# A change to a kernel

A Trainium2 kernel in Tile. Each change is traced through the code before it is run; then its result is given, and at the end why.

## The inputs

From the reference program:

~~~python
kernel_name = 'mk_gnn_resnorm_d1_gnn_r16_4ca5b6'
~~~

The reference program's inputs, by name, type and shape:

~~~text
x: float32 [3125, 768]
src: int32 [53125]
dst: int32 [53125]
edge_type_3: int32 [53125]
L0_gnn_W1: float32 [3, 768, 768]
L0_gnn_q1: float32 [768, 4]
L0_gnn_k1: float32 [768, 4]
L0_gnn_b1: float32 [768]
L0_gnn_W2: float32 [3, 768, 768]
L0_gnn_q2: float32 [768, 1]
L0_gnn_k2: float32 [768, 1]
L0_gnn_b2: float32 [768]
~~~

## The kernel

This version passes the check below. Parts that the changes do not touch are left out, as marked.

~~~python
from contextlib import ExitStack
import concourse.bass as bass
import concourse.tile as tile
from concourse import mybir
from concourse._compat import with_exitstack
from concourse.masks import make_identity
F32 = mybir.dt.float32
F32R = mybir.dt.float32r
F16 = mybir.dt.float16
BF = mybir.dt.bfloat16
I32 = mybir.dt.int32
AF = mybir.ActivationFunctionType
ALU = mybir.AluOpType
AX = mybir.AxisListType
ENG = mybir.EngineType
PSUM = bass.MemoryType.PSUM
DRAM = bass.MemoryType.DRAM
P = 128
NEG_SLOPE = 0.2
EPS = 1e-16
LN_EPS = 1e-5
BIG = float(2**100)
NOWHERE = 1 << 13
GRP = 8
def _index(ap):
    return bass.IndirectOffsetOnAxis(ap=ap, axis=0)
SL = 17
CAP = SL * P
SLF = 14
FRONT = 256
# ... lines 31 to 37 stand in the diff
    tc: tile.TileContext,
    x: bass.AP,
    src: bass.AP,
    dst: bass.AP,
    etype: bass.AP,
    layers,
    out: bass.AP,
):
    nc = tc.nc
    N, D = x.shape
    R = layers[0]["W"].shape[0]
    E = src.shape[0]
    NB = (N + P - 1) // P
    NP = NB * P
    DT = D // P
    HALF = D // 2
    l1, l2 = layers
    H1 = l1["H"]
    F1 = D // H1
    EP = 125
    ET = E // EP
    assert EP * ET == E and D % P == 0 and H1 == 4 and l2["H"] == 1 and R == 3
    RW = D + 4
    HW = RW // 2
    CW = F1 + 1
    LL = FRONT + E + BACK
    NK = (NB - 1) * SL + SLF
    V, S, G, T = nc.vector, nc.scalar, nc.gpsimd, nc.tensor
    OOB = float(1 << 20)
    dram = ctx.enter_context(tc.tile_pool(name="fdram", bufs=1, space=DRAM))
    keep = ctx.enter_context(tc.tile_pool(name="keep", bufs=1))
    first_rows = {0: 0, 1: 1, 2: 2}
    ed_d = dram.tile([4, LL], F32, name="ed_d")
    dr_d = dram.tile([1, LL], BF, name="dr_d")
    tab1 = dram.tile([NP * R, RW], F32, name="ftab1")
    tab2 = dram.tile([(N + P) * R, RW], F32, name="ftab2")
    kt1 = dram.tile([NP * R, 4], F32, name="kt1")
    xb_d = dram.tile([NP + P, D], F32, name="xb_d")
    q1_d = dram.tile([NP + P, H1 * R * 3], BF, name="q1_d")
    w2_d = dram.tile([R * DT * P, 2 * D], F32, name="w2_d")
    ident = keep.tile([P, P], F32, name="fident")
    make_identity(nc, ident)
    row = keep.tile([P, P], F32, name="frow")
    G.iota(row, pattern=[[1, P]], base=0, channel_multiplier=0, allow_small_or_imprecise_dtypes=True)
    col = keep.tile([P, 1], F32, name="fcol")
    G.iota(col, pattern=[[0, 1]], base=0, channel_multiplier=1, allow_small_or_imprecise_dtypes=True)
    rel3 = keep.tile([P, R, 3], F32, name="rel3")
    for r in range(R):
        V.memset(rel3[:, r, :], float(r))
    starts = keep.tile([1, 3, 32], I32, name="starts")
    V.memset(starts, 0)
    n_all = keep.tile([P, NB + 1], F32, name="n_all")
    V.memset(n_all, 0.0)
    s_all = keep.tile([P, NB + 1], F32, name="s_all")
    V.memset(s_all, 0.0)
    cols = keep.tile([P, NB + 1], F32, name="cols")
    V.tensor_copy(cols[:, 0:1], col)
# ... lines 95 to 99 left out
    dl = keep.tile([P, NB, SL + 1], F32, name="fdl")
    rel = keep.tile([P, NB, SL], F32, name="rel")
    pall = keep.tile([P, NB, SL, H1], F32, name="pall")
    q2s = keep.tile([P, NB, R, 3], BF, name="q2s")
# ... lines 104 to 112 left out
    class Buffers:
# ... lines 114 to 118 left out
        def __getitem__(self, key):
            t = share[self.at[key]]
            return t if key[0] == "row" else t[:, :D]
# ... lines 122 to 124 left out
        def free(self, *key):
            self.spare.append(self.at.pop(key))
            self.go()
        def go(self):
            while self.waiting and self.spare:
                key = self.waiting.pop(0)
                self.at[key] = self.spare.pop(0)
# ... lines 132 to 139 left out
    def prepare(work, bank, wide, half):
# ... lines 141 to 147 left out
        padb = work.tile([P, BACK // P], BF, name="padb")
# ... lines 149 to 159 left out
        V.tensor_scalar(dB, di, BIG, None, op0=ALU.mult)
# ... lines 161 to 167 left out
        V.scalar_tensor_tensor(rx, si, float(R), ti, op0=ALU.mult, op1=ALU.add)
# ... lines 169 to 191 left out
        V.tensor_tensor(junk, dB, win[:, P:ET + P], op=ALU.is_equal)
# ... lines 193 to 201 left out
        T.matmul(pc[:1, :2], ones, cnt, start=True, stop=True)
        V.tensor_copy(bad, pc[:1, :2])
        yield
    def transposes(psum, blocks):
        pts = []
        for i in range(DT // 2):
            pt = psum.tile([P, 2, 2 * P], F32, name=f"pt{i}", bufs=2)
            for f in range(2):
                for c, a in enumerate(blocks):
                    T.transpose(pt[:, f, c * P:(c + 1) * P], a[:, (2 * i + f) * P:(2 * i + f + 1) * P], ident)
            pts.append(pt)
        return pts
    def split_parts(work, pts, w, name="t"):
        parts = []
        for i, pt in enumerate(pts):
            H, L = (work.tile([P, 2, w if name != "t" else 2 * P], F32R, name=f"{name}{s}{i}",
                              bufs=2 if name == "t" else 1) for s in "HL")
            S.copy(H[:, :, :w], pt[:, :, :w])
# ... lines 220 to 222 left out
    def times(to, a, parts):
        w = to.shape[-1]
        n = 0
        for i, hl in enumerate(parts):
            for t in hl:
                for f in range(2):
                    T.matmul(to, a[:, 2 * i + f, :], t[:, f, :w], start=(n == 0), stop=(n == 2 * DT - 1))
                    n += 1
    def weights_kq(buf, work, psum, bank, wk, kqs, wH, wL, nodes, more):
# ... lines 232 to 241 left out
        def turn(m):
            raw = [buf["W", 2 * m + c] for c in range(2)]
            pts = transposes(psum, raw)
            for c in range(2):
                i = 2 * m + c
                S.copy(wH[:, i, :D], raw[c])
# ... lines 248 to 250 left out
        def product(m, parts):
# ... lines 252 to 255 left out
            S.copy(sm[:16], pk[:16, :2 * P])
            return r, t, sm
        def place(r, t, sm):
            pb = bank[:, 2 * P:]
            for c in range(2):
                T.transpose(pb[:, c * 16:(c + 1) * 16], sm[:16, c * P:(c + 1) * P], ident[:16, :16])
# ... lines 262 to 270 left out
        for m in range(M + 2):
# ... lines 272 to 274 left out
            if 0 <= m - 1 < M:
                prod[m - 1] = product(m - 1, got.pop(m - 1))
            if 0 <= m - 2 < M:
                place(*prod.pop(m - 2))
            more(1)
    def nodes_kq(buf, pre, work, psum, bank, wk, kqs, wH, wL, qq, more, edges_ready):
# ... lines 281 to 283 left out
        def turn(m):
# ... lines 285 to 288 left out
            if m > 1:
                place(m - 2, prod.pop(m - 2))
            return split_parts(work, pts, nb * P, "t" if m else "t0")
        def product(m, parts):
# ... lines 293 to 296 left out
            S.copy(sm[:48, :w], pk[:48])
            return sm
        def place(m, sm):
# ... lines 300 to 303 left out
            for c in range(nb):
                T.transpose(pb[:, c * 48:(c + 1) * 48], sm[:48, c * P:(c + 1) * P], ident[:48, :48])
            g = work.tile([P, 2, 48], F32, name="g48", bufs=2)
            S.copy(g[:, :nb], pb[:, :48 * nb].rearrange("p (c k) -> p c k", c=nb))
# ... lines 308 to 316 left out
        def first(i):
            g, i = divmod(i, 3)
            r, c = divmod(g, 2)
            if i == 0 and c == 0:
                buf.want("row", r)
# ... lines 322 to 324 left out
            for t in (2 * i, 2 * i + 1):
                for n, (a, w) in enumerate(((tH, wH), (tH, wL), (tL, wH))):
                    T.matmul(po[g][:, :HALF], a[:, t % 2, :], w[:, r * DT + t, c * HALF:(c + 1) * HALF],
# ... lines 328 to 330 left out
            o = buf["row", r]
            if c == 0:
                G.memset(o.rearrange("p (h f) -> p h f", h=H1)[:, :, F1:CW], 1.0)
            S.copy(o.rearrange("p (h f) -> p h f", h=H1)[:, 2 * c:2 * c + 2, :F1],
                   po.pop(g)[:, :HALF].rearrange("p (h f) -> p h f", h=2))
            if c == 1:
                nc.scalar.dma_start(tab1[:P * R, :].rearrange("(p r) f -> p r f", r=R)[:, r, :], o)
                buf.free("row", r)
# ... lines 339 to 352 left out
        for m in range(1, NCH + 2):
            if m >= NCH:
                place(m - 2, prod.pop(m - 2))
# ... lines 356 to 365 left out
    def base(b):
        return SLF + (b - 1) * SL if b else 0
    def slots(b):
        return SL if b else SLF
    def slot(k):
        return divmod(k - SLF + SL, SL) if k >= SLF else (0, k)
    ends = {base(b) + slots(b) - 1 for b in range(NB)}
# ... lines 373 to 394 left out
    def a_load(pre, b):
        s = a_st[b] = {}
        r0 = start(b, regs)
        s["T"] = pre.tile([3 * (SL + 1), P], F32, name="T", bufs=2)
        nc.sync.dma_start(s["T"], at(ed_d, 0, 0, [[LL, 3], [P, SL + 1], [1, P]], r0))
    def a_load2(work, b):
        s = a_st[b]
        r0 = start(b, regs)
        s["sT"] = work.tile([P, CAP], BF, name="sT", bufs=2)
        nc.sync.dma_start(s["sT"], at(dr_d, 0, 0, [[0, P], [1, CAP]], r0))
        s["q"] = work.tile([P, H1 * R * 3], BF, name="q1", bufs=2)
# ... lines 406 to 412 left out
    def second_weights(r, wH, wL):
        i = slice(r * DT, (r + 1) * DT)
        w = w2_d[r * DT * P:(r + 1) * DT * P, :].rearrange("(i p) (s c f) -> p s i c f", p=P, s=2, c=2)
        for c in range(2):
            for s, o in ((0, wH), (1, wL)):
                nc.scalar.dma_start(o.bitcast(F32)[:, i, c * HW:c * HW + HALF], w[:, s, :, c])
                yield
        V.tensor_copy(wH[:, i, HALF:HW], wkq2[:, i])
        V.tensor_sub(wL[:, i, HALF:HW], wkq2[:, i], wH[:, i, HALF:HW].bitcast(F32))
    def phase1(pre, work, psum, wH, wL, qq):
# ... lines 423 to 429 left out
        st = a_st
# ... lines 431 to 436 left out
        def a_index(b):
# ... lines 438 to 440 left out
            T.transpose(pT[:, :n], s["T"], ident[:n, :n])
        def a_index2(b):
            pT = st[b]["pi"]
            c = SL + 1
            V.tensor_scalar(dl[:, b, :], pT[:, c:2 * c], 1.0 / BIG, n_all[:, b:b + 1], op0=ALU.mult,
                            op1=ALU.subtract)
            inv = work.tile([P, SL], F32, name="inv", bufs=2)
            V.tensor_scalar(inv, dl[:, b, :SL], float(P), OOB, op0=ALU.is_ge, op1=ALU.mult)
# ... lines 449 to 455 left out
        def a_next(b):
            s = st[b]
            pT = s["pi"]
            T.matmul(pT[:, 64:65], ident[0:1, 0:1].to_broadcast([1, P]), dl[0:1, b, slots(b):slots(b) + 1],
# ... lines 460 to 466 left out
            V.tensor_scalar(junk, dl[:, b, :SL], own, 0.0, op0=ALU.is_lt, op1=ALU.add, accum_out=s["cnt"])
        def a_next2(b):
            s = st[b]
            pT = s["pi"]
            T.matmul(pT[:, 66:67], rel3[:, 1, 0:1].to_broadcast([P, P]), s["cnt"], start=True, stop=True)
# ... lines 472 to 488 left out
        def a_q(b):
            s = st[b]
            V.tensor_scalar(s["sT"], s["sT"], cols[:, b:b + 1], None, op0=ALU.is_equal)
            s["oh"] = work.tile([P, SL, R * 3], F32, name="oh", bufs=2)
            V.tensor_tensor(s["oh"], rel[:, b, :, None].to_broadcast([P, SL, R * 3]),
                            rel3.rearrange("p r s -> p (r s)")[:, None, :].to_broadcast([P, SL, R * 3]),
                            op=ALU.is_equal)
        def a_q2(b):
# ... lines 497 to 500 left out
            for j in range(SL):
                T.matmul(pq[:, j // hs, (j % hs) * nq:(j % hs + 1) * nq], s["sT"][:, j * P:(j + 1) * P],
                         s["q"], start=True, stop=True)
            s["pq"] = pq
        def a_q3(b):
# ... lines 506 to 510 left out
            for c in range(2):
                n = min(hs, SL - c * hs)
                V.tensor_tensor(tq[:, c * hs:c * hs + n],
                                pq[:, c, :n * nq].rearrange("p (j h k) -> p j h k", j=n, h=H1),
                                s["oh"][:, c * hs:c * hs + n, None, :].to_broadcast([P, n, H1, R * 3]), op=ALU.mult)
            s["qe"] = work.tile([P, SL, H1], F32, name="qe", bufs=2)
            V.tensor_reduce(s["qe"], tq, AX.X, ALU.add)
        def a_alpha(b):
# ... lines 519 to 522 left out
            V.scalar_tensor_tensor(s["al"][:, 1:SL + 1, :], a, NEG_SLOPE, a, op0=ALU.mult, op1=ALU.max)
        def a_max(b):
            s = st[b]
            pa = psum.tile([P, 512], F32, name="pa", bufs=1)
            for c in range(3):
                T.transpose(pa[:H1 * SL, c * P:(c + 1) * P],
                            s["al"].rearrange("p j h -> p (j h)")[:, c * H1:(c + SL) * H1], ident)
            s["pa"] = pa
        def a_scan(b):
            s = st[b]
            pa, f = s["pa"], s["f"]
            F, B = (share[i][:H1 * SL, b % 2 * HW:b % 2 * HW + n] for i, n in ((7, 3 * P), (8, 2 * P)))
# ... lines 535 to 539 left out
            S.activation(s["e"], s["e"], AF.Exp)
        def a_back(b):
            s = st[b]
            T.transpose(s["pa"][:, 3 * P:3 * P + H1 * SL], s["e"], ident[:H1 * SL, :H1 * SL])
        def a_put(b):
            V.tensor_copy(pall[:, b].rearrange("p j h -> p (j h)"), st.pop(b)["pa"][:, 3 * P:3 * P + H1 * SL])
# ... lines 546 to 549 left out
        def d_turn(b):
            xr = xs.pop(b)
            xt[b] = work.tile([P, 2, DT, P], F32R, **spare.get(b, dict(name="xT", bufs=2)))
            pt = psum.tile([P, 2, 512], F32, name="px", bufs=1)
            for t in range(DT):
                T.transpose(pt[:, t // 3, (t % 3) * P:(t % 3 + 1) * P], xr[:, t * P:(t + 1) * P], ident)
            p3 = pt[:, :, :3 * P]
            st["x", b] = xr, p3
        def d_split(b):
            xr, p3 = st.pop(("x", b))
            xT = xt[b].rearrange("p s (c t) n -> p s c (t n)", c=2)
            S.copy(xT[:, 0], p3)
# ... lines 562 to 565 left out
        def d_group(n, b, r, c):
# ... lines 567 to 570 left out
            for t in range(DT):
                i = r * DT + t
                sl = slice(c * HALF, (c + 1) * HALF)
                for s, w in ((0, wH), (0, wL), (1, wH)):
                    m = T.matmul(po[:, :HALF], xT[:, s, t, :], w[:, i, sl], start=(n == 0), stop=(n == 3 * DT - 1))
                    if n % 6 == 0:
                        tc.add_manual_dep(m.ins, gathered[g, (3 * k + n // 6) * slots(g) // 18].name, behind,
# ... lines 578 to 581 left out
        def d_row(b, r, c):
            po = st.pop(("po", b, r, c))
# ... lines 584 to 587 left out
            S.copy(to, po[:, :HALF].rearrange("p (h f) -> p h f", h=2))
# ... lines 589 to 602 left out
        def w_split(i):
            w = w2.pop(i)
            hl = work.tile([P, 2, D], F32R, name="w2hl", bufs=1)
            S.copy(hl[:, 0, :], w)
            V.tensor_sub(hl[:, 1, :], w, hl[:, 0, :].bitcast(F32))
            for s in range(2):
                j = work.tile([P, D], BF, name="w2j", bufs=1)
                V.scalar_tensor_tensor(j, w, 1.0, kq2[:, s, :], op0=ALU.mult, op1=ALU.mult,
# ... lines 611 to 619 left out
        q1s = work.tile([P, NB, H1 * R, 3], BF, name="q1s", bufs=1)
        split3([q1s[:, :, :, i] for i in range(3)], qq.rearrange("p b h r -> p b (h r)"), work, [P, NB, H1 * R])
        nc.sync.dma_start(q1_d[:NP, :].rearrange("(b p) k -> p b k", p=P), q1s.rearrange("p b k s -> p b (k s)"))
        nc.sync.dma_start(q1_d[NP:, :], als[0].rearrange("p j h -> p (j h)")[:, :H1 * R * 3 // 2].bitcast(BF))
# ... lines 624 to 628 left out
        def a_gathers(b):
            for j in range(slots(b)):
# ... lines 631 to 656 left out
        for n in range(max(ev) + 1):
# ... lines 658 to 673 left out
            if 9 <= m < 25:
                next(w2s, None)
# ... lines 676 to 684 left out
    def phase2(work, psum, wH, wL):
# ... lines 686 to 688 left out
        gs = share
        NG = len(gs)
# ... lines 691 to 694 left out
        st = {}
        blk = {}
        order = range(NB)
        ends2 = ends
        def gather(k):
            b, j = slot(k)
            gather_rows(gs[k % NG], tab1, b, j)
        def whole(k):
            return k < 8 and k % 2 == 1
        def high(k):
            b, j = slot(k)
            g = gs[k % NG]
            if whole(k):
                sel = work.tile([P, H1, P], F32, name="L", bufs=3)
                for h in range(H1):
                    V.tensor_scalar(sel[:, h], row, dl[:, b, j:j + 1], pall[:, b, j, h:h + 1],
                                    op0=ALU.is_equal, op1=ALU.mult)
                st[k] = sel
                return
            H = work.tile([P, RW], F32R, name="H", bufs=4)
            for h in range(H1):
                c = slice(h * CW, (h + 1) * CW)
                S.activation(H[:, c], g[:, c], AF.Copy, scale=pall[:, b, j, h:h + 1])
            sel = work.tile([P, P], F32R, name="sel", bufs=4)
            (V if k % 3 == 0 else G).tensor_scalar(sel, row, dl[:, b, j:j + 1], None, op0=ALU.is_equal)
            st[k] = [sel, H]
        def low(k):
            if whole(k):
                return
            b, j = slot(k)
            g = gs[k % NG]
            H = st[k][1]
            L = work.tile([P, RW], F32R, name="L", bufs=3)
            for h in range(H1):
                c = slice(h * CW, (h + 1) * CW)
                V.scalar_tensor_tensor(L[:, c], g[:, c], pall[:, b, j, h:h + 1], H[:, c].bitcast(F32),
                                       op0=ALU.mult, op1=ALU.subtract)
            st[k].append(L)
        def sums(k):
            b, j = slot(k)
            if j == 0:
                blk[b] = {"acc": psum.tile([P, 2, 512], F32, name="acc", bufs=2)}
            acc = blk[b]["acc"]
            if whole(k):
                sel = st.pop(k)
                for h in range(H1):
                    c = slice(h % 2 * CW, (h % 2 + 1) * CW)
                    T.matmul(acc[:, h // 2, c], sel[:, h], gs[k % NG][:, h * CW:(h + 1) * CW], start=False,
                             stop=(k in ends2), skip_group_check=True)
                return
            sel, H, L = st.pop(k)
            for i, a in enumerate((H, L)):
                for c in range(2):
                    T.matmul(acc[:, c, :HW], sel, a[:, c * HW:(c + 1) * HW], start=(j == 0 and i == 0),
                             stop=(k in ends2 and i == 1), skip_group_check=True)
        def e_y(b):
            s = blk[b]
            acc = s["acc"][:, :, :HW].rearrange("p c (h f) -> p c h f", h=2)
            rz = work.tile([P, 2, 2], F32, name="rz", bufs=2)
            V.tensor_scalar(rz, acc[:, :, :, F1], EPS, None, op0=ALU.add)
            V.reciprocal(rz, rz)
            y = s["y"] = work.tile([P, D], F32, name="y", bufs=1)
            for h in range(H1):
                f = slice(h * F1, (h + 1) * F1)
                V.scalar_tensor_tensor(y[:, f], acc[:, h // 2, h % 2, :F1], rz[:, h // 2, h % 2:h % 2 + 1],
                                       bias1[:, f], op0=ALU.mult, op1=ALU.add)
        def e_x(b):
            s = blk[b]
            s["ey"] = work.tile([P, D], F32, name="ey", bufs=1)
            S.activation(s["ey"], s["y"], AF.Exp)
        def e_h(b):
            s = blk[b]
            V.tensor_scalar(s["ey"], s["ey"], 1.0, -1.0, op0=ALU.min, op1=ALU.add)
            V.scalar_tensor_tensor(s["ey"], s["y"], 0.0, s["ey"], op0=ALU.max, op1=ALU.add)
        def e_t(b):
            s = blk[b]
            pt = psum.tile([P, 2, 512], F32, name="pt", bufs=1)
            s["hT"] = work.tile([P, 2, DT, P], F32R, name="hT", bufs=2)
            for t in range(DT):
                T.transpose(pt[:, t // 3, (t % 3) * P:(t % 3 + 1) * P], s["ey"][:, t * P:(t + 1) * P], ident)
            s["pt"] = pt
        def e_s(b):
            s = blk[b]
            p3 = s["pt"][:, :, :3 * P]
            hT = s["hT"].rearrange("p s (c t) n -> p s c (t n)", c=2)
            S.copy(hT[:, 0], p3)
        def e_s2(b):
            s = blk[b]
# ... lines 783 to 785 left out
        def d_part(b, r, c, i):
            s = blk[b]
# ... lines 788 to 790 left out
            wd = HW if c == 0 else HALF
            sl = slice(c * HW, c * HW + wd)
            for t in (2 * i, 2 * i + 1):
                for n, (k, w) in enumerate(((0, wH), (0, wL), (1, wH))):
                    T.matmul(po[:, :wd], hT[:, k, t, :], w[:, r * DT + t, sl], start=(t == 0 and n == 0),
                             stop=(t == DT - 1 and n == 2))
        def d_row(b, r, c):
            s = blk[b]
            wd = HW if c == 0 else HALF
            po = s["po", r, c]
            o = s["o"] = rows[(b * R + r) % 3] if c == 0 else s["o"]
            S.copy(o[:, c * HW:c * HW + wd], po[:, :wd])
            if c == 0:
                if r == 0:
                    s["q"] = work.tile([P, R], F32, name="q2", bufs=2)
                V.tensor_copy(s["q"][:, r:r + 1], po[:, HALF + 1:HW])
            else:
                nc.sync.dma_start(nodes(b, tab2.rearrange("(n r) f -> n r f", r=R))[:, r, :], o)
        def d_q(b):
            split3([q2s[:, b, :, i] for i in range(3)], blk[b]["q"], work, [P, R])
        ev = {}
        def when(k, f, *a):
            ev.setdefault(k, []).append((f, a))
        LAG = 8
        first = SLF + LAG - 1
        for d, f in ((0, e_h), (1, e_t), (1, e_s), (1, e_s2)):
            when(first + d, f, order[0])
        for i, b in enumerate(order):
            e = SLF + i * SL + LAG
            if i > 0:
                for d, f in ((0, e_y), (1, e_x), (2, e_h), (3, e_t), (4, e_s), (4, e_s2)):
                    when(e + d, f, b)
            e += 6
            for m in range(6 * R):
                rc = divmod(m // 3, 2)
                k = e + m * SL // (6 * R) if i else first + 2 + m * (SL + 6) // (6 * R)
                when(k, d_part, b, *rc, m % 3)
                if m % 3 == 2:
                    when(k + 1, d_row, b, *rc)
            when(e + 2 + SL, d_q, b)
        for k in range(max(ev) + 1):
            if k < NK:
                gather(k)
            if k in (14, 19, 23, 26, 28):
                next(last_w2, None)
            if 0 <= k - LAG < NK:
                sums(k - LAG)
            if k == first:
                e_y(order[0])
                e_x(order[0])
            if 0 <= k - LAG + 2 < NK:
                low(k - LAG + 2)
            if 0 <= k - LAG + 3 < NK:
                high(k - LAG + 3)
            for f, a in ev.get(k, []):
                f(*a)
            if k == NK + LAG:
                for b in range(len(xbs)):
                    x_load3(b)
    def x_load3(b):
        nc.sync.dma_start(xbs[b % len(xbs)], nodes(b, xb_d))
    def phase3(work, psum):
# ... lines 853 to 859 stand in the diff
            V.memset(t, 0.0)
        blk = {}
        st = {}
        whole_dep = mybir.DependencyInfo(mybir.DependencyClass.Sync, mybir.DependencyReason.DATA)
        stored = []
        one = work.tile([1, P], BF, name="one", bufs=1)
        V.memset(one, 1.0)
        def gather(k):
            b, j = slot(k)
            gather_rows(gs[:, k % NG, :], tab2, b, j)
        def a_load(b):
            s = blk[b] = {}
            r0 = start(b, regs)
            s["f"] = work.tile([SL, 3 * P + 1], F32, name="f", bufs=2)
            nc.sync.dma_start(s["f"], at(ed_d, 3, -P - 1, [[P, SL], [1, 3 * P + 1]], r0))
            s["d"] = work.tile([1, CAP], BF, name="d", bufs=2)
            nc.sync.dma_start(s["d"], at(dr_d, 0, 0, [[CAP, 1], [1, CAP]], r0))
        def a_spread(b, i):
            s = blk[b]
            if i == 0:
                s["sT"] = work.tile([P, CAP], BF, name="sT", bufs=1)
            n = min(4, SL - 4 * i) * P
            bc = psum.tile([P, 512], F32, name="bc", bufs=2)
            T.matmul(bc[:, :n], one, s["d"][:, 4 * i * P:4 * i * P + n], start=True, stop=True)
            s["bc", i] = bc, n
        def a_spread2(b, i):
            s = blk[b]
            bc, n = s["bc", i]
            S.copy(s["sT"][:, 4 * i * P:4 * i * P + n], bc[:, :n])
        def a_q(b):
            s = blk[b]
            V.tensor_scalar(s["sT"], s["sT"], cols[:, b:b + 1], None, op0=ALU.is_equal)
            s["oh"] = work.tile([P, SL, R * 3], F32, name="oh", bufs=2)
            V.tensor_tensor(s["oh"], rel[:, b, :, None].to_broadcast([P, SL, R * 3]),
                            rel3.rearrange("p r s -> p (r s)")[:, None, :].to_broadcast([P, SL, R * 3]),
                            op=ALU.is_equal)
        def a_q2(b):
            s = blk[b]
            nq = R * 3
            pq = s["pq"] = psum.tile([P, 512], F32, name="pq", bufs=1)
            for j in range(SL):
                T.matmul(pq[:, j * nq:(j + 1) * nq], s["sT"][:, j * P:(j + 1) * P],
                         q2s[:, b].rearrange("p r s -> p (r s)"), start=True, stop=True)
        def a_q3(b):
            s = blk[b]
            oh = s["oh"]
            V.tensor_mul(oh, oh, s["pq"][:, :SL * R * 3].rearrange("p (j k) -> p j k", j=SL))
            s["qe"] = work.tile([P, SL], F32, name="qe", bufs=2)
            V.tensor_reduce(s["qe"], oh, AX.X, ALU.add)
        def a_alpha(b):
            s = blk[b]
            a = work.tile([P, SL], F32, name="a", bufs=2)
            i = 0
            while i < slots(b):
                c = (base(b) + i) % NG
                n = min(slots(b) - i, NG - c)
                V.tensor_add(a[:, i:i + n], s["qe"][:, i:i + n], gs[:, c:c + n, HALF])
                i += n
            if i < SL:
                V.tensor_copy(a[:, i:], s["qe"][:, i:])
            al = als[b % 2]
            V.scalar_tensor_tensor(al[:, 1:SL + 1], a, NEG_SLOPE, a, op0=ALU.mult, op1=ALU.max)
        def a_turn(b):
            pa = blk[b]["pa"] = psum.tile([P, 512], F32, name="pa", bufs=1)
            for c in range(3):
                T.transpose(pa[:SL, c * P:(c + 1) * P], als[b % 2][:, c:c + SL], ident)
        def a_scan(b):
            s = blk[b]
            pa, f = s["pa"], s["f"]
            F = work.tile([SL, 3 * P], F32, name="F", bufs=1)
            V.tensor_tensor_scan(F, f[:, 0:3 * P], pa[:SL, :3 * P], -3e38, op0=ALU.add, op1=ALU.max)
            B = work.tile([SL, 2 * P], F32, name="B", bufs=1)
            V.tensor_tensor_scan(B[:, ::-1], f[:, P + 1:3 * P + 1][:, ::-1], F[:, P:3 * P][:, ::-1], -3e38,
                                 op0=ALU.add, op1=ALU.max)
            s["e"] = work.tile([SL, P], F32, name="e", bufs=2)
            V.tensor_sub(s["e"], pa[:SL, P:2 * P], B[:, :P])
        def a_exp(b):
            e = blk[b]["e"]
            S.activation(e, e, AF.Exp)
        def a_back(b):
            s = blk[b]
            T.transpose(s["pa"][:, 3 * P:3 * P + SL], s["e"], ident[:SL, :SL])
        def a_put(b):
            s = blk[b]
            s["p"] = work.tile([P, SL], F32, name="p2", bufs=3)
# ... lines 945 to 984 stand in the diff
                V.memset(lim[:, 0, j:j + 1], 32.0 * WINDOW[j][0])
# ... lines 986 to 992 stand in the diff
            V.tensor_mul(v[0], v[0], v[1])
            V.tensor_tensor(v[1], d, own[:, :, None].to_broadcast([P, NB, SL]), op=ALU.is_lt)
# ... lines 995 to 1000 stand in the diff
            V.tensor_add(flag, bad[:, 0:1], bad[:, 1:2])
        def e_y(b):
            s = blk[b]
            acc = s["acc"]
            rz = work.tile([P, 1], F32, name="rz", bufs=2)
            V.tensor_scalar(rz, acc[:, 1, D + 2 - HW:D + 3 - HW], EPS, None, op0=ALU.add)
            V.reciprocal(rz, rz)
            y = s["y"] = xbs[b % len(xbs)]
            yc = y.rearrange("p (c f) -> p c f", c=2)
            V.scalar_tensor_tensor(yc, acc[:, :, :HALF], rz, yc, op0=ALU.mult, op1=ALU.add)
        def e_n(b):
            s = blk[b]
            y = s["y"]
            stats = work.tile([P, 2, V.BN_STATS_DIM], F32, name="stats", bufs=2)
            for c in range(2):
                V.bn_stats(stats[:, c, :], y[:, c * HALF:(c + 1) * HALF])
            s["mv"] = work.tile([P, V.BN_AGGR_DIM], F32, name="mv", bufs=2)
            V.bn_aggr(s["mv"], stats)
            s["sd"] = work.tile([P, 1], F32, name="sd", bufs=2)
            V.tensor_scalar(s["sd"], s["mv"][:, 1:2], LN_EPS, None, op0=ALU.add)
        def e_sd(b):
            sd = blk[b]["sd"]
            S.activation(sd, sd, AF.Sqrt)
        def e_low(b):
            s = blk[b]
            sd = s["sd"]
            V.reciprocal(sd, sd)
            s["low"] = work.tile([P, 1], F32, name="low", bufs=2)
            V.scalar_tensor_tensor(s["low"], s["mv"][:, 0:1], -1.0, sd, op0=ALU.mult, op1=ALU.mult)
        def e_out(b):
            s = blk[b]
            y = s["y"]
            S.activation(y, y, AF.Identity, bias=s["low"], scale=s["sd"])
            if b == NB - 1:
                i = G.indirect_dma_start(out=out, out_offset=_index(oidx), in_=y, in_offset=None, bounds_check=N - 1,
                                         oob_is_err=False)
            elif b == 0:
                i = nc.sync.dma_start(out[0:P, :], y)
            else:
                n = nc.sync.value_load(starts[0:1, 2, b:b + 1], min_val=0, max_val=N - P)
                i = nc.sync.dma_start(out[bass.ds(n, P), :], y)
            if b > 0:
                tc.add_manual_dep(i.ins, stored[-1].name, whole_dep, reason="the next group's rows go over this one's")
            stored.append(i.ins)
# ... lines 1045 to 1051 stand in the diff
                when(max(base(b) - 4, 2) + 2 * i, a_spread, b, i)
                when(max(base(b) - 4, 2) + 1 + 2 * i, a_spread2, b, i)
            for d, f in ((10, a_q), (11, a_q2), (12, a_q3)):
                when(max(base(b) - 4, 2) + d, f, b)
# ... lines 1056 to 1076 stand in the diff
            two = pall.rearrange("p b j h -> p (b j h)")
            xbs = [t[:, :D] for t in share] + [two[:, i * D:(i + 1) * D] for i in range(2)]
            with tc.tile_pool(name="wbuf", bufs=1) as wbuf:
                wH = wbuf.tile([P, R * DT, D + 2], F32R, name="wH")
                wL = wbuf.tile([P, R * DT, D + 2], F32R, name="wL")
                with tc.tile_pool(name="pre", bufs=1) as pre:
                    qq = pre.tile([P, NB, H1, R], F32, name="qq")
                    with tc.tile_pool(name="work0", bufs=1) as work, tc.tile_pool(
                        name="psum0", bufs=1, space=PSUM
                    ) as psum:
                        bank = psum.tile([P, 512], F32, name="bank")
                        bits = prepare(work, bank, share[8], share[6].bitcast(BF))
                        def more(n):
                            for _ in range(n):
                                next(bits, None)
                        buf = Buffers()
                        more(1)
                        wk, kqs = (work.tile([P, DT, P], F32R, name=n) for n in ("wk", "kqs"))
                        def edges_ready():
                            more(100)
                            a_load(pre, 0)
                        turns = nodes_kq(buf, pre, work, psum, bank, wk, kqs, wH, wL, qq, more, edges_ready)
                        weights_kq(buf, work, psum, bank, wk, kqs, wH, wL, next(turns), more)
                        next(turns)
                    with tc.tile_pool(name="work1", bufs=1) as work, tc.tile_pool(
                        name="psum1", bufs=1, space=PSUM
                    ) as psum:
                        phase1(pre, work, psum, wH, wL, qq)
                with tc.tile_pool(name="work2", bufs=1) as work, tc.tile_pool(name="psum2", bufs=1, space=PSUM) as psum:
                    phase2(work, psum, wH, wL)
            with tc.tile_pool(name="work3", bufs=1) as work, tc.tile_pool(name="psum3", bufs=1, space=PSUM) as psum:
                phase3(work, psum)
    return nc.values_load(flag, min_val=0, max_val=1 << 24)
@with_exitstack
def kernel_body(
    ctx: ExitStack,
    tc: tile.TileContext,
    x: bass.AP,
    src: bass.AP,
    dst: bass.AP,
    etype: bass.AP,
    layers,
    out: bass.AP,
):
    nc = tc.nc
    N, D = x.shape
    R = layers[0]["W"].shape[0]
    E = src.shape[0]
    NB = (N + P - 1) // P
    NP = NB * P
    DT = D // P
    HALF = D // 2
    EP = 125
    ET = E // EP
    assert EP * ET == E and D % P == 0
    NS = (E + NB * P) // P + 1
    NSP = (NS + GRP - 1) // GRP * GRP
# ... lines 1134 to 1136 left out
    const = ctx.enter_context(tc.tile_pool(name="const", bufs=1))
# ... lines 1138 to 1140 left out
    ident16 = const.tile([P, P], BF, name="ident16")
    nc.vector.tensor_copy(ident16, ident)
    row = const.tile([P, P], F32, name="row")
    nc.gpsimd.iota(row, pattern=[[1, P]], base=0, channel_multiplier=0,
                   allow_small_or_imprecise_dtypes=True)
    col = const.tile([P, 1], F32, name="col")
    nc.gpsimd.iota(col, pattern=[[0, 1]], base=0, channel_multiplier=1,
                   allow_small_or_imprecise_dtypes=True)
    rec = const.tile([P, NS, 4], I32, name="rec")
    dl = const.tile([P, NS], F32, name="dl")
# ... lines 1151 to 1153 left out
    drow_d = dram.tile([NSP, P], BF, name="drow_d")
# ... lines 1155 to 1182 left out
    def table_rows(ly, work):
        H = ly["H"]
        F = D // H
        rows = [work.tile([P, D + 2 * H], F32, name=f"row{i}", bufs=1) for i in range(3)]
# ... lines 1187 to 1189 left out
    def dense(ly, block, w, rows, tab, qtab, work, psum, before=None):
# ... lines 1191 to 1193 left out
        RW = D + 2 * H
# ... lines 1195 to 1197 left out
        for b in range(NB):
# ... lines 1199 to 1201 left out
            xb = ahead.pop(0)
# ... lines 1203 to 1231 left out
    def count_edges(prep):
# ... lines 1233 to 1242 left out
        blk = prep.tile([EP, ET], I32, name="blk")
        nc.vector.tensor_single_scalar(blk, dsti, 7, op=ALU.logical_shift_right)
        erec = prep.tile([EP, ET, 4], I32, name="erec")
        nc.vector.memset(erec[:, :, 3:4], 0)
        nc.vector.scalar_tensor_tensor(erec[:, :, 0], eti, float(NP), srci, op0=ALU.mult, op1=ALU.add)
        nc.vector.scalar_tensor_tensor(erec[:, :, 1], eti, float(NP), dsti, op0=ALU.mult, op1=ALU.add)
        nc.vector.scalar_tensor_tensor(erec[:, :, 2], blk, -float(P), dsti, op0=ALU.mult, op1=ALU.add)
        oh = prep.tile([EP, NB, ET], BF, name="oh")
        nc.vector.tensor_tensor(oh, blk[:, None, :].to_broadcast([EP, NB, ET]),
                                row[:EP, :NB, None].to_broadcast([EP, NB, ET]), op=ALU.is_equal)
# ... lines 1253 to 1263 left out
        nc.vector.tensor_scalar(below, row[:EP, :EP], col[:EP], None, op0=ALU.is_gt)
# ... lines 1265 to 1267 left out
    def place_edges(prep, psum, erec, oh, s, cnt, below, ones):
# ... lines 1269 to 1280 left out
        base = prep.tile([EP, NB], F32, name="base")
        nc.vector.tensor_scalar(base, start[:EP, :NB], float(P), -1.0, op0=ALU.mult, op1=ALU.add)
        nc.vector.tensor_add(base, base, pc[:EP, 1, :NB])
        nc.vector.tensor_add(s, s, base[:, :, None].to_broadcast([EP, NB, ET]))
# ... lines 1285 to 1289 left out
        lo = prep.tile([EP, ET], I32, name="lo")
        hi = prep.tile([EP, ET], I32, name="hi")
        nc.vector.tensor_single_scalar(lo, pi, P - 1, op=ALU.bitwise_and)
        nc.vector.tensor_single_scalar(hi, pi, 7, op=ALU.logical_shift_right)
        to = prep.tile([EP, ET], I32, name="to")
        nc.vector.scalar_tensor_tensor(to, lo, float(NS), hi, op0=ALU.mult, op1=ALU.add)
        scattered = []
        for t in range(ET):
            i = nc.gpsimd.indirect_dma_start(out=rec_d, out_offset=_index(to[:, t:t + 1]),
                                             in_=erec[:, t, :], in_offset=None)
            tc.declare_no_dep(i.ins, group="records", reason="no two edges share a row")
# ... lines 1301 to 1303 left out
        nc.gpsimd.iota(ks, pattern=[[1, NS]], base=0, channel_multiplier=0,
# ... lines 1305 to 1312 left out
        for b in range(NB):
            at, end = start[:, b:b + 1], start[:, b + 1:b + 2]
            nc.vector.scalar_tensor_tensor(sb, ks, at, sb, op0=ALU.is_ge, op1=ALU.add)
            nc.vector.scalar_tensor_tensor(first, ks, at, first, op0=ALU.is_equal, op1=ALU.add)
            nc.vector.scalar_tensor_tensor(last, ks1, end, last, op0=ALU.is_equal, op1=ALU.add)
        nc.vector.tensor_scalar(first, first, -4.0 * BIG, None, op0=ALU.mult)
        nc.vector.tensor_scalar(last, last, -float(NOWHERE), float(NOWHERE), op0=ALU.mult, op1=ALU.add)
        nc.vector.scalar_tensor_tensor(last, sb, float(P), last, op0=ALU.mult, op1=ALU.add)
        nc.vector.tensor_scalar(dest, last, col, None, op0=ALU.add)
        return scattered
    def read_slots(prep, psum, scattered):
# ... lines 1324 to 1327 left out
        nc.vector.tensor_copy(dl, rec[:, :, 2])
        for k0 in range(0, NSP, P):
# ... lines 1330 to 1332 left out
            nc.tensor.transpose(pd[:m, :], dl[:, k0:k0 + m], ident)
            dr = prep.tile([P, P], BF, name="dr", bufs=2)
# ... lines 1335 to 1338 left out
    def edges(ly, tab, qtab, agg, work, psum):
        H = ly["H"]
        F = D // H
        RW = D + 2 * H
        AW = D + H if H > 1 else RW
        m_old = work.tile([P, H], F32, name="m", bufs=6)
        nc.vector.memset(m_old, 0.0)
        acc = work.tile([P, AW], F32, name="acc", bufs=5)
        nc.vector.memset(acc, 0.0)
        state = {"m": m_old, "acc": acc}
        st = {}
        def load(k):
            if k % GRP == 0:
                st["drow"] = work.tile([P, GRP, P], BF, name="drow", bufs=3)
# ... lines 1353 to 1358 left out
        def scores(k):
# ... lines 1360 to 1362 left out
            nc.vector.scalar_tensor_tensor(al, al, NEG_SLOPE, al, op0=ALU.mult, op1=ALU.max)
            sT = work.tile([P, P], F32, name="sT", bufs=6)
            nc.vector.tensor_scalar(sT, s["drow"], col, None, op0=ALU.is_equal)
            pen = work.tile([P, P], BF, name="pen", bufs=4)
            nc.vector.tensor_scalar(pen, s["drow"], col, -BIG, op0=ALU.not_equal, op1=ALU.mult)
            sel = work.tile([P, P], F32, name="sel", bufs=7)
            nc.vector.tensor_scalar(sel, row, dl[:, k:k + 1], None, op0=ALU.is_equal)
            s.update(al=al, sT=sT, pen=pen, sel=sel)
# ... lines 1371 to 1395 left out
            nc.tensor.matmul(pm, s["sT"], s["m"], start=True, stop=True)
            s.update(pm=pm)
        def weights(k):
# ... lines 1399 to 1404 left out
            for h in range(H):
                nc.scalar.activation(sw[:, h, :], s["sel"], AF.Copy, scale=p[:, h:h + 1])
            s.update(sw=sw)
        def sums(k):
            s = st[k]
            po = psum.tile([P, 2, 512], F32, name="po", bufs=2)
            if H == 1:
                c = RW // 2
                for i in range(2):
                    nc.tensor.matmul(po[:, i, :c], s["sw"][:, 0, :], s["g"][:, i * c:(i + 1) * c],
                                     start=True, stop=True)
            else:
                c = F + 1
                for h in range(H):
                    j = h % 2
                    nc.tensor.matmul(po[:, h // 2, j * c:(j + 1) * c], s["sw"][:, h, :],
                                     s["g"][:, h * c:(h + 1) * c], start=(j == 0), stop=(j == 1),
                                     skip_group_check=True)
            s.update(po=po)
        def gather_up(k):
            s = st[k]
            acc = work.tile([P, AW], F32, name="acc", bufs=5)
            old = state["acc"]
            if H == 1:
                nc.vector.scalar_tensor_tensor(
                    acc.rearrange("p (c f) -> p c f", c=2), old.rearrange("p (c f) -> p c f", c=2), s["sc"],
                    s["po"][:, :, :AW // 2], op0=ALU.mult, op1=ALU.add)
            else:
                c = F + 1
                for h in range(H):
                    nc.vector.scalar_tensor_tensor(
                        acc[:, h * c:(h + 1) * c], old[:, h * c:(h + 1) * c], s["sc"][:, h:h + 1],
                        s["po"][:, h // 2, (h % 2) * c:(h % 2 + 1) * c], op0=ALU.mult, op1=ALU.add)
            state["acc"] = acc
            s.update(acc=acc)
        def store(k):
            i = nc.gpsimd.indirect_dma_start(out=agg, out_offset=_index(dest[:, k:k + 1]), in_=st.pop(k)["acc"],
# ... lines 1442 to 1445 left out
        stages = [(load, 0), (scores, 3), (by_node, 4), (maxima, 5), (by_edge, 6), (weights, 7), (sums, 8),
# ... lines 1447 to 1452 left out
    def per_node(ly, n, a, plus, work):
# ... lines 1454 to 1460 left out
        for h in range(H):
            f = slice(h * F, (h + 1) * F)
            nc.vector.scalar_tensor_tensor(y[:n, f], a3[:n, h, :F], rz[:n, h:h + 1], plus[:n, f],
                                           op0=ALU.mult, op1=ALU.add)
        return y
    def spread_bias(ly, work):
        b = work.tile([P, D], F32, name="bias", bufs=1)
# ... lines 1468 to 1470 left out
    def tables(n, ly):
        RW = D + 2 * ly["H"]
        AW = D + ly["H"] if ly["H"] > 1 else RW
# ... lines 1474 to 1478 left out
    with tc.tile_pool(name="prep", bufs=1) as prep, tc.tile_pool(name="dwork", bufs=2) as work, tc.tile_pool(
# ... lines 1480 to 1496 left out
    with tc.tile_pool(name="ework", bufs=2) as work, tc.tile_pool(name="epsum", bufs=2, space=PSUM) as psum:
        w2, kq2 = load_weights(l2)
        edges(l1, tab1, qtab1, agg1, work, psum)
    with tc.tile_pool(name="dwork2", bufs=2) as work, tc.tile_pool(name="dpsum2", bufs=2, space=PSUM) as psum:
# ... lines 1501 to 1517 left out
    with tc.tile_pool(name="ework2", bufs=2) as work, tc.tile_pool(name="epsum2", bufs=2, space=PSUM) as psum:
        edges(l2, tab2, qtab2, agg2, work, psum)
    with tc.tile_pool(name="fwork", bufs=3) as work:
        bias2 = spread_bias(l2, work)
        for b in range(NB):
# ... lines 1523 to 1539 left out
            nc.vector.scalar_tensor_tensor(low[:n], mv[:n, 0:1], -1.0, sd[:n], op0=ALU.mult, op1=ALU.mult)
            o = work.tile([P, D], F32, name="o")
            nc.scalar.activation(o[:n], y[:n], AF.Identity, bias=low[:n], scale=sd[:n])
            nc.scalar.dma_start(out[b * P:b * P + n, :], o[:n])
_INS = ["x", "src", "dst", "edge_type_3"] + [f"L0_gnn_{n}{i}" for i in (1, 2) for n in ("W", "q", "k", "b")]
def kernel(**inputs):
# ... lines 1546 to 1557 left out
    layers = [
        {**{n: args[f"L0_gnn_{n}{i}"] for n in ("W", "q", "k", "b")}, "H": int(inputs[f"L0_gnn_q{i}"].shape[1]),
         "name": f"sums{i}"}
# ... lines 1561 to 1572 left out
~~~

## The check

Each version is built for the chip and then run in the instruction-level simulator with its race detector on. The run must end, and the outputs must be finite and agree with the reference within bounds. A version can fail by a data race, a semaphore race, a deadlock, NaN or inf, wrong values, a read of memory that it has not written, or a refusal by the build. The simulator fills memory that was never written with NaN and refuses most reads of bytes that still belong to an earlier tile. Tile gives a tile its slot at its first write; tiles of one tag take their slots in the order in which the code first writes them, while other ready work may be reordered; a deadlock over slots is found when the kernel is built.

## Change 1, to the kernel above

~~~diff
--- before.py
+++ after.py
@@ -31,7 +31,7 @@
 BACK = CAP + P + 256
 WINDOW = ((0,), (0,), (0,), (0, 1), (0, 1), (0, 1), (1,), (1, 2), (1, 2), (1, 2), (2,), (2, 3), (2, 3), (2, 3),
           (2, 3), (3,), (3,))
-ROUNDS = ((3, 11), (4, 12), (5, 13), (2, 9), (0, 7, 15), (1, 8, 16), (6, 14, 10))
+ROUNDS = ((0, 7, 15), (1, 8, 16), (2, 9), (3, 11), (4, 12), (6, 14, 10), (5, 13))
 @with_exitstack
 def kernel_body(
     ctx: ExitStack,
@@ -853,7 +853,7 @@
         for i in range(2):
             xbs.append(work.tile([P, D], F32, name=f"xb3_{i}", bufs=1))
             x_load3(len(xbs) - 1)
-        NG = 43
+        NG = 44
         gs = work.tile([P, NG, RW], F32, name="G", bufs=1)
         als = [work.tile([P, SL + 2], F32, name=f"al2_{i}", bufs=1) for i in range(2)]
         for t in als:
@@ -945,40 +945,31 @@
             V.tensor_copy(s["p"], s["pa"][:, 3 * P:3 * P + SL])
             s["np"] = work.tile([P, SL], F32, name="np2", bufs=3)
             V.tensor_scalar(s["np"], s["pa"][:, 3 * P:3 * P + SL], -1.0, None, op0=ALU.mult)
-        def late(k):
-            return k >= NK - SL
-        def in_turn(k):
-            b, i = slot(k)
-            o = [j for r in ROUNDS for j in r if j < slots(b)]
-            return b, o[i]
-        def high(k):
-            b, j = in_turn(k)
-            p = blk[b]["p"][:, j:j + 1]
-            lo, hi = WINDOW[j][0] * 32, WINDOW[j][-1] * 32 + 32
-            sel = work.tile([P, 64], F32, name="selp", bufs=10)[:, :hi - lo]
-            if late(k) and k % 2:
-                V.tensor_scalar(sel, row[:, lo:hi], dl[:, b, j:j + 1], p, op0=ALU.is_equal, op1=ALU.mult)
-            else:
-                S.activation(sel, row[:, lo:hi], AF.Abs, bias=dl[:, b, j:j + 1], scale=-1.0)
-                S.activation(sel, sel, AF.Relu, bias=p, scale=blk[b]["np"][:, j:j + 1])
-            st[b, j] = sel
-        def sums(k):
-            b, j = in_turn(k)
-            n = slots(b)
-            if not any(j == [i for i in r if i < n][-1] for r in ROUNDS):
-                return
-            if "acc" not in blk[b]:
+        def rounds(b):
+            return [[j for j in r if j < slots(b)] for r in ROUNDS]
+        def high(b, n):
+            for j in rounds(b)[n]:
+                p = blk[b]["p"][:, j:j + 1]
+                lo, hi = WINDOW[j][0] * 32, WINDOW[j][-1] * 32 + 32
+                sel = work.tile([P, 64], F32, name="selp", bufs=10)[:, :hi - lo]
+                if b == NB - 1 and j % 2:
+                    V.tensor_scalar(sel, row[:, lo:hi], dl[:, b, j:j + 1], p, op0=ALU.is_equal, op1=ALU.mult)
+                else:
+                    S.activation(sel, row[:, lo:hi], AF.Abs, bias=dl[:, b, j:j + 1], scale=-1.0)
+                    S.activation(sel, sel, AF.Relu, bias=p, scale=blk[b]["np"][:, j:j + 1])
+                st[b, j] = sel
+        def sums(b, n):
+            if n == 0:
                 blk[b]["acc"] = psum.tile([P, 2, 512], F32, name="acc", bufs=2)
             acc = blk[b]["acc"]
-            o = [(i, t) for r in ROUNDS for i in r if i < n for t in WINDOW[i]]
-            now = [(i, t) for i, t in o if i in next(r for r in ROUNDS if j in r)]
+            o = [(j, t) for r in rounds(b) for j in r for t in WINDOW[j]]
             for c in range(2):
-                for i, t in now:
+                for j, t in o:
+                    if j not in rounds(b)[n]:
+                        continue
                     u = [x for x, y in o if y == t]
-                    T.matmul(acc[32 * t:32 * t + 32, c, :HW], st[b, i][:, 32 * (t - WINDOW[i][0]):][:, :32],
-                             gs[:, (base(b) + i) % NG, c * HW:(c + 1) * HW], start=(i == u[0]), stop=(i == u[-1]))
-            for i, t in now:
-                st.pop((b, i), None)
+                    T.matmul(acc[32 * t:32 * t + 32, c, :HW], st[b, j][:, 32 * (t - WINDOW[j][0]):][:, :32],
+                             gs[:, (base(b) + j) % NG, c * HW:(c + 1) * HW], start=(j == u[0]), stop=(j == u[-1]))
         def windows():
             lim = work.tile([P, 2, SL], F32, name="lim", bufs=1)
             for j in range(SL):
@@ -986,7 +977,7 @@
                 V.memset(lim[:, 1, j:j + 1], 32.0 * WINDOW[j][-1] + 32.0)
             own = work.tile([P, NB], F32, name="own3", bufs=1)
             V.tensor_sub(own, n_all[:, 1:NB + 1], n_all[:, :NB])
-            v = [work.tile([P, NB, SL], F32, name=f"v{i}", bufs=1) for i in range(2)]
+            v = [work.tile([P, NB, SL], BF, name=f"v{i}", bufs=1) for i in range(2)]
             d = dl[:, :, :SL]
             V.tensor_tensor(v[0], d, lim[:, 0, None, :].to_broadcast([P, NB, SL]), op=ALU.is_ge)
             V.tensor_tensor(v[1], d, lim[:, 1, None, :].to_broadcast([P, NB, SL]), op=ALU.is_lt)
@@ -995,6 +986,8 @@
             V.tensor_tensor(v[1], v[1], v[0], op=ALU.is_gt)
             out_ = work.tile([P, 1], F32, name="outside", bufs=1)
             V.tensor_reduce(out_, v[1].rearrange("p b j -> p (b j)"), AX.X, ALU.add)
+            return out_
+        def windows2(out_):
             po = psum.tile([P, 512], F32, name="bc", bufs=2)
             T.matmul(po[:1, :1], out_, rel3[:, 1, 0:1], start=True, stop=True)
             V.tensor_add(bad[:, 0:1], bad[:, 0:1], po[:1, :1])
@@ -1045,7 +1038,7 @@
         ev = {}
         def when(k, f, *a):
             ev.setdefault(k, []).append((f, a))
-        LAG = SL + 11
+        LAG = SL + 10
         for b in range(NB):
             when(max(base(b) - 12, 0), a_load, b)
             for i in range(5):
@@ -1056,21 +1049,24 @@
             e = base(b) + slots(b)
             for d, f in ((2, a_alpha), (3, a_turn), (4, a_scan), (5, a_exp), (6, a_back), (7, a_put)):
                 when(e + d, f, b)
+            s = base(b) + LAG + max(slots(b) - SL, -1)
+            for n in range(len(ROUNDS)):
+                when(s + 2 * n - 2, high, b, n)
+                when(s + 2 * n, sums, b, n)
+            s += 2 * len(ROUNDS)
             if b + len(xbs) < NB:
-                when(e + LAG + 20, x_load3, b + len(xbs))
-            for d, f in ((1, e_y), (2, e_n), (5, e_sd), (6, e_low), (8, e_out)):
-                when(e + LAG + d, f, b)
+                when(s + 23, x_load3, b + len(xbs))
+            for d, f in ((0, e_y), (1, e_n), (4, e_sd), (5, e_low), (7, e_out)):
+                when(s + d, f, b)
         for k in range(max(ev) + 1):
             if k < NK:
                 gather(k)
-            if 0 <= k - LAG < NK:
-                sums(k - LAG)
             for f, a in ev.get(k, []):
                 f(*a)
-            if k == SL:
-                windows()
-            if 0 <= k - LAG + 3 < NK:
-                high(k - LAG + 3)
+            if k == 0:
+                outside = windows()
+            if k == 12:
+                windows2(outside)
     with tc.manual_schedule():
         with tc.tile_pool(name="share", bufs=1) as pool:
             share = [pool.tile([P, RW], F32, name=f"share{i}") for i in range(9)]
~~~

### Trace

1. The diff, hunk by hunk.
- `ROUNDS` is reordered; the members of each round stay.
- `NG` goes from 43 to 44, so `gs` grows by one row of RW floats.
- `high` and `sums` become per-round events. They touch tag `selp` (10 bufs), tag `acc` (2 bufs, two banks each) and `st[b, j]`.
- `v0` and `v1` become BF.
- `windows` is split: the vector part runs at k == 0. `windows2`, which takes a PSUM tile of tag `bc` (2 bufs), runs at k == 12. Before, both ran at k == SL = 17.
- `LAG` is now 27, and the epilogue events and `x_load3` move.

2. Does every PSUM quadrant get one start and one stop? For b > 0 the first round (0, 7, 15) gives the pairs (0,0), (7,1), (7,2), (15,3), so all four quadrants start there. For b = 0, `slots(0)` = 14 and the rounds are (0,7), (1,8), (2,9), (3,11), (4,12), (6,10), (5,13). None is empty. Quadrant 3 starts at j = 11 in round 3. The last round has j = 5 for t = 0 and 1, and j = 13 for t = 2 and 3, so the stops fall there. The Trainium skill's PSUM page says a start clears only the bank and the quadrants written, so a late start in quadrant 3 leaves the others alone. `start=(j == u[0])` uses the same order `o` that the loop walks. The sums are complete.

3. Does a gather overwrite a row before its sum is emitted? For b > 0, `s` = base + 27 and the sums run at base + 27, 29, ..., 39. Row j = 0 is overwritten by `gather(base + 44)`. For b = 0, `s` = 0 + 27 + max(-3, -1) = 26, so the sums run at 26 to 38 and the overwrite comes at 44. `a_alpha` reads at base + 19 (16 for b = 0). `(base(b) + j) % NG` matches `k % NG`. The ring of 44 holds.

4. Is `p` there before `high`? `a_put` runs at base + 24 and the first `high` at base + 25; for b = 0 these are 21 and 24. At step s + 2n the list holds `sums(b, n)` and then `high(b, n + 1)`, so at most six `selp` tiles are claimed against ten. The last sum of b = 0 is at 38 and the first `high` of b = 1 at 14 + 25 = 39; later blocks are at base + 39 and base + 42. No overlap.

5. Epilogue: the last sum is at s + 12 and `e_y` at s + 14, both of the original `s`. `e_out` is at base + 48 and `x_load3` at base + 64, after the output DMA that reads the same buffer. The load is emitted after its readers, so it is ordered behind them. `acc` has two tiles; the next block's first sum, at base + 44, takes the other one. This closes.

6. BF `v` tiles hold comparison results 0 or 1 and their products, exact in BF. The reduce writes `out_` in F32 and the matmul takes F32 on both sides. `outside` is set at k == 0, before k == 12. `dl` and `n_all` come from phase 1. Operands are legal.

7. Space: `gs` grows by 3088 bytes with RW = 772 (DT = 6 from the 3 + 3 transposes), while the two `v` tiles shrink by 68 bytes per block together. The total cannot be formed, since tiles of `keep` are in lines left out. This remains a small risk.

8. Does the `bc` tile of `windows2` find a slot at k = 12? The start of the schedule has to be run by hand. For b = 0, `max(base(b) - 4, 2)` = 2: `a_spread` at 2, 4, 6, 8, 10, `a_spread2` at 3, 5, 7, 9, 11, `a_q` at 12, `a_q2` at 13. For b = 1, base = 14 and the start is 10: `a_spread` at 10, 12, 14, 16, 18 and `a_spread2` at 11, 13, and so on.
The `bc` tiles in code order: block 0 i0 A, i1 B, i2 A, i3 B, i4 A (k = 10), block 1 i0 B (k = 10), block 1 i1 A (k = 12), then `windows2` wants B (k = 12).
Slot B is freed by `a_spread2(1, 0)`, the ScalarE copy emitted at k = 11.

9. Can that copy run? It is the first write of block 1's `sT`, and `s["sT"] = work.tile([P, CAP], BF, name="sT", bufs=1)` has one slot. Block 0's `sT` is still to be read by `a_q(0)` at 12 and by the 17 matmuls of `a_q2(0)` at 13. So the copy waits for TensorE work emitted at k = 13.
On TensorE the order of the code is `a_spread(1, 1)`, `windows2`'s `T.matmul(po[:1, :1], ...)`, then `a_q2(0)`. The `windows2` matmul waits for slot B, B waits for the copy, the copy waits for `a_q2(0)`, and `a_q2(0)` stands behind the `windows2` matmul.

10. Did the earlier version have the same loop? There the next `bc` after block 1 i1 was block 1 i2 at k = 14, after `a_q2(0)` at 13; `windows` came at 17. So `sT` with one slot was harmless: TensorE reached `a_q2(0)` without a third `bc` claim. The move to k = 12 puts a claim in the one-step gap.

11. Could another wait break the ring? `a_q(0)` on VectorE needs block 0's copy i4, emitted at 11 ahead of block 1's copy, so it can run. VectorE's add in `windows2` follows `a_q(0)` and does not hold it. Block 1 i1 takes A, free after that same copy. Only a scheduler that lifts `a_q2(0)` over the waiting `windows2` matmul would escape. Its tag `pq` differs, so plain slot order does not forbid that. But everything stands under `with tc.manual_schedule():`, whose name suggests that each engine keeps the code's order. The printed lines do not define it.

12. Weighing: indexing, accumulation, ring and epilogue close. The one fault followed through is the cycle of `bc` slot B, the single `sT` slot and TensorE order, met at build time. The residual doubts are whether manual scheduling keeps strict engine order, and the space for one more row. The forecast is a deadlock over slots.

Verdict before the run: it deadlocks (chance of passing: 27 in 100).

### Result

The version deadlocked.

~~~text
DeadlockException: Deadlock detected!
Tile f_21412 (needed by I-21413, InstDMACopy from kernel.py::874) is waiting for a slot of tag 'f' (without tag= or offset=, a tile's tag is its name) of pool 'work3' (bufs=2); all of that tag's slots are held by f_21226, f_21285.
Tile sT_21325 (needed by I-21332, InstTensorCopy from kernel.py::888) is waiting for a slot of tag 'sT' (without tag= or offset=, a tile's tag is its name) of pool 'work3' (bufs=1); all of that tag's slots are held by sT_21282.
Tile bc_21341 (needed by I-21342, InstMatmult from kernel.py::992) is waiting for a slot of tag 'bc' (without tag= or offset=, a tile's tag is its name) of pool 'psum3' (bufs=2); all of that tag's slots are held by bc_21326, bc_21339.
If the tiles on a line above must be live at the same time, raise bufs= for their tag or give some of them another tag.
  line 1559, in kernel: with _tile.TileContext(nc) as tc:
~~~

## Trying a fix

Steps 8 and 9 found this fault. `bc_21341` is the `windows2` tile and `bc_21326` is block 1's first spread, whose copy I-21332 wants `sT_21325` while block 0 holds `sT_21282`. `f_21412` is a consequence. Emitting `windows2` after `a_q2(0)` suffices, without another buffer.

~~~diff
--- before.py
+++ after.py
@@ -1066,5 +1066,5 @@
             if k == 0:
                 outside = windows()
-            if k == 12:
+            if k == 13:
                 windows2(outside)
     with tc.manual_schedule():
~~~

At k = 13 the event list emits `a_q2(0)` before `windows2`, so TensorE can release block 0's `sT`, the copy can free a `bc` slot, and the `windows2` matmul can follow. The spread at 14 finds the slot released by the copy emitted at 13. The split, the round order and 44 rows stay, with no added space. The leftover risks are the SBUF total for `gs` and a later wait or value fault that the deadlock hid. Chance of passing: 85 in 100.

The patched version passed the check.

The passing run confirms that emitting `windows2` after `a_q2(0)` removes the deadlock, and that no later fault of order, space or values was hidden by it; the patched version was not run on a chip. The patch cures the fault for the check. It gives up one step of the earlier placement and keeps the split of `windows`, the round order and `NG = 44`.

## Why change 1 failed

The rule that decides is slot reuse: a slot goes to the next tile only after the old tile's last use, read or write. It comes from how Tile allots the slots of a tag. That TensorE keeps the order of the code is inferred from `manual_schedule()` and the reported deadlock. In the earlier kernel `if k == SL:` placed the claim at k = 17, after `a_q2(0)`, and that protected these lines.

On a chip. The build stops while the instructions are being ordered, so no program exists and nothing reaches a chip.

The trace in hindsight. The forecast was right, and steps 8 and 9 decided it. Step 11 rested on a guess, that `tc.manual_schedule()` keeps each engine's code order; the deadlock supports it here. Step 7 rested on left-out lines for the space of a 44th row; the patched version keeps `NG = 44` and passes, so the space suffices. Step 6 took the writer of `n_all` from lines left out. The patched version also bears out, for the simulator, the trace's findings that the rounds, the ring and the epilogue close. The trace did not mention the `f` tag, whose wait follows from the same stall.

To carry over. When a step that claims a tile of a shared tag is moved in a hand-ordered schedule, list that tag's claims in code order around the new place. Check that the release each claim needs does not depend, through any chain of slot or data waits, on work issued after the claim on the claiming engine. Here the chain ran through a one-slot tag.
